# A change to a kernel

A Trainium2 kernel in raw Bass. Each change is traced through the code before it is run; then its result is given, and at the end why.

## The inputs

The reference program's inputs, by name, type and shape:

~~~text
x: float32 [8, 128, 512]
ctx_4096: float32 [8, 128, 512]
mask_BxSxS2_bk0: bool [8, 128, 128]
g_xattn: float32 [1]
g_ffn: float32 [1]
L0_xattn_position_bias: float32 [32, 128, 128]
L0_xattn_ln_weight: float32 [512]
L0_xattn_w_q: float32 [4096, 512]
L0_xattn_w_k: float32 [4096, 512]
L0_xattn_w_v: float32 [4096, 512]
L0_xattn_w_out: float32 [512, 4096]
L0_ffn_base_W: float32 [512, 512]
L0_ffn_base_b: float32 [512]
L0_ffn_router_W: float32 [15, 512]
L0_ffn_router_b: float32 [15]
L0_ffn_A: float32 [8, 16, 512]
L0_ffn_B: float32 [8, 512, 16]
L0_ffn_expert_map: int32 [15]
~~~

## The kernel

This version passes the check below. Parts that the changes do not touch are left out, as marked.

~~~python
from contextlib import ExitStack
import concourse.bass as bass
from concourse import mybir
F32 = mybir.dt.float32
F32R = mybir.dt.float32r
U8 = mybir.dt.uint8
I32 = mybir.dt.int32
ALU = mybir.AluOpType
ACT = mybir.ActivationFunctionType
AX = mybir.AxisListType
P = 128
B, S, D = 8, 128, 512
# ... lines 13 to 15 left out
BH = B // HALVES
TH = BH * S
G = H // 2
UNITS = 4 * G
JOBS = 2 * G
PLAIN = 2
NR, E, R = 15, 8, 16
ER = E * R
RW = ER + 16
LN_EPS = 1e-5
RMS_EPS = 1e-5
LORA_SCALE = 2.0
MASKED = 2.0 ** 100
B11, B21, B12, B22 = 0, 1, 2, 3
X_KEPT = {B11: 0, B21: 1, B22: 2}
T1, T2, T3, T4 = 0, 1, 2, 3
A11, A12, S1, S2, S3, S4, A22, A21 = range(8)
def build(nc, x, ctxT, mask, g_xattn, g_ffn, bias, lnw, wqk, wv, wo, baseT, base_b, loraR, router_b,
          lora_B, expert_map, qk_units, out):
    with ExitStack() as ctx:
        def psum(name, shape):
            return ctx.enter_context(nc.psum_tensor(name, shape, F32))
        def sem(name):
            return ctx.enter_context(nc.semaphore(name))
        def sb(name, shape, dt=F32):
            return ctx.enter_context(nc.sbuf_tensor(name, shape, dt))
        c_hi, c_lo = sb("c_hi", [P, 4, 2, TH], F32R), sb("c_lo", [P, 4, 2, TH], F32R)
        acc = sb("acc", [P, B, D])
        bias_sb = sb("bias_sb", [P, 2, S])
        maskneg = sb("maskneg", [P, B, S])
        mask8 = sb("mask8", [P, B, S], U8)
# ... lines 47 to 52 stand in the diff
        gate = sb("gate", [P, 2])
        tgate = sb("tgate", [P, 2])
        half_neg = sb("half_neg", [P, BH])
        bn6 = sb("bn6", [P, 2, BH, 6])
        mv = sb("mv", [P, 2, BH, 2])
        rstd_in, rstd = sb("rstd_in", [P, 2, BH]), sb("rstd", [P, 2, BH])
        rms_in, rms_r = sb("rms_in", [P, 2, BH]), sb("rms_r", [P, 2, BH])
        rb_bc = sb("rb_bc", [P, NR])
        emap = sb("emap", [P, NR], I32)
        emap_f = sb("emap_f", [P, NR])
        eidx = sb("eidx", [P, E], I32)
        eidx_f = sb("eidx_f", [P, E])
        onehot = sb("onehot", [P, E, NR])
        lg = sb("lg", [P, BH, NR])
        lmax, lsum, lrec = sb("lmax", [P, BH]), sb("lsum", [P, BH]), sb("lrec", [P, BH])
        le, probs = sb("le", [P, BH, NR]), sb("probs", [P, BH, NR])
        top8 = sb("top8", [P, BH, 8])
        rest = sb("rest", [P, BH, NR])
        chosen = sb("chosen", [P, BH, NR])
        we = sb("we", [P, BH, E])
        with ExitStack() as first_phase:
            def sb_a(name, shape, dt=F32):
                return first_phase.enter_context(nc.sbuf_tensor(name, shape, dt))
            t_hi, t_lo = sb_a("t_hi", [P, 4, 2, TH], F32R), sb_a("t_lo", [P, 4, 2, TH], F32R)
            x_hi, x_lo = sb_a("x_hi", [P, 3, 2, TH], F32R), sb_a("x_lo", [P, 3, 2, TH], F32R)
            stage = sb_a("stage", [P, 4, 2, TH])
            w_raw = sb_a("w_raw", [P, 2, 8, 2 * DH])
            w_hi, w_lo = sb_a("w_hi", [P, 2, 7, 2 * DH], F32R), sb_a("w_lo", [P, 2, 7, 2 * DH], F32R)
            U1 = sb_a("U1", [P, TH])
            U2 = sb_a("U2", [P, 2, TH])
# ... lines 83 to 87 left out
        V_hi, V_lo = sb("V_hi", [P, B, 2 * DH], F32R), sb("V_lo", [P, B, 2 * DH], F32R)
# ... lines 89 to 94 left out
        o_raw = sb("o_raw", [P, 2, D])
# ... lines 96 to 104 left out
        x_again = sb("x_again", [P, BH, D])
# ... lines 106 to 112 left out
        QP = psum("QP", [P, TH])
        Ob = psum("Ob", [P, D])
        ld_w0 = [sem("ld_w0a"), sem("ld_w0b")]
        ld_w = [sem("ld_w0"), sem("ld_w1")]
        ld_c = [[sem(f"ld_c{k}_{c}") for c in range(2)] for k in range(4)]
        ld_x = [sem("ld_xA"), sem("ld_xB")]
        ld_lnw, ld_mask, ld_gate, ld_small = sem("ld_lnw"), sem("ld_mask"), sem("ld_gate"), sem("ld_small")
        ld_bias = [sem("ld_bias0"), sem("ld_bias1")]
        ld_bb, ld_wv, ld_o = sem("ld_bb"), sem("ld_wv"), sem("ld_o")
        ld_qk = [sem("ld_qk0"), sem("ld_qk1")]
        ld_base, ld_lora, ld_loraB = sem("ld_base"), sem("ld_lora"), sem("ld_loraB")
        ld_x2 = [sem("ld_x2A"), sem("ld_x2B")]
        st = [sem(f"st{i}") for i in range(4)]
        stored = [sem("stored0"), sem("stored1")]
        ident_zero, ident_done, consts_done = sem("ident_zero"), sem("ident_done"), sem("consts_done")
        c_hi_done = [sem(f"c_hi_done{k}") for k in range(4)]
        c_lo_done = [sem(f"c_lo_done{k}") for k in range(4)]
        ct_done, xt_done = sem("ct_done"), sem("xt_done")
        t_hi_done = [sem(f"t_hi_done{k}") for k in range(4)]
        t_lo_done = [sem(f"t_lo_done{k}") for k in range(4)]
        w0_hi, w0_lo, plain_done = sem("w0_hi"), sem("w0_lo"), sem("plain_done")
        s_add, w1_hi, w1_lo, w2_hi, w2_lo = (sem(n) for n in ("s_add", "w1_hi", "w1_lo", "w2_hi", "w2_lo"))
        m_done = {i: sem(f"m{i}_done") for i in range(1, 8)}
        u1_done, u2_done, u3_done = sem("u1_done"), sem("u2_done"), sem("u3_done")
        c11_done, c12_done, c22_done = sem("c11_done"), sem("c12_done"), sem("c22_done")
        unit_hi_done = [sem(f"unit_hi_done{i}") for i in range(4)]
        unit_lo_done = [sem(f"unit_lo_done{i}") for i in range(4)]
        bn_done, stats_done, ms_done = sem("bn_done"), sem("stats_done"), sem("ms_done")
        rstd_done, rms_done = sem("rstd_done"), sem("rms_done")
        mean_done, scale_done, centred_done = sem("mean_done"), sem("scale_done"), sem("centred_done")
        hidden_done, xn_done, xt_psum, xev_done = (sem(n) for n in ("hidden_done", "xn_done", "xt_psum", "xev_done"))
# ... lines 144 to 149 stand in the diff
            "p_hi_done", "a_hi_done", "p_lo_done", "a_lo_done"))
        small_s_done, small_a_done, exp_done = sem("small_s_done"), sem("small_a_done"), sem("exp_done")
        bm_done, bms_done, a_rest_done = sem("bm_done"), sem("bms_done"), sem("a_rest_done")
        s_done, max_done, rinv_done, rscale_done, norm_done = (sem(n) for n in (
            "s_done", "max_done", "rinv_done", "rscale_done", "norm_done"))
        v_done, v_hi_done, v_lo_done = sem("v_done"), sem("v_hi_done"), sem("v_lo_done")
        o_done, acc_done = sem("o_done"), sem("acc_done")
        f_w_hi, f_w_lo = sem("f_w_hi"), sem("f_w_lo")
        f_u, f_x1, f_bn, f_mv = sem("f_u"), sem("f_x1"), sem("f_bn"), sem("f_mv")
        f_stat, f_rstd, f_y = sem("f_stat"), sem("f_rstd"), sem("f_y")
        f_yt, f_yhi, f_ylo = sem("f_yt"), sem("f_yhi"), sem("f_ylo")
        f_rl, f_lg, f_chain, f_exp = sem("f_rl"), sem("f_lg"), sem("f_chain"), sem("f_exp")
        f_hw, f_hwt, f_hwhi, f_hwlo = sem("f_hw"), sem("f_hwt"), sem("f_hwhi"), sem("f_hwlo")
        f_base, f_x1b, f_out, f_tb = sem("f_base"), sem("f_x1b"), sem("f_out"), sem("f_tb")
        block = ctx.enter_context(nc.Block())
        def reached(eng, s, n):
            if not isinstance(n, int) or n > 0:
                eng.wait_ge(s, n)
        def f32(ap):
            return ap.bitcast(F32)
        def tok(j):
            return slice(j * S, (j + 1) * S)
        def flat(t):
            names = "abcd"[:len(t.shape) - 1]
            return t.ap().rearrange(f"p {' '.join(names)} -> p ({' '.join(names)})")
        X = [flat(Sb)[:, 0:D], flat(Sb)[:, D:2 * D]]
        Y = flat(Ab)[:, 0:D]
        Z = [flat(Ab)[:, D:2 * D], Kb[:, :]]
        C11, C12, C22 = flat(Vb), Ob[:, :], Ob[:, :]
        xT_bank = QP[:, :]
# ... lines 180 to 209 left out
        late_banks = [Ob[:, :], flat(Vb), Ob[:, :], flat(Vb), QP[:, :], Kb[:, :], QP[:, :], Kb[:, :]]
        FIRST_LATE = 2 * UNITS - B
# ... lines 212 to 217 left out
        def _(sp):
# ... lines 219 to 231 left out
            def load_wo(g):
                reached(sp, wo_lo_done, g)
                sp.dma_start(o_raw[:, :, :], wo[g, :, :, :]).then_inc(ld_o, 16)
# ... lines 235 to 244 left out
            for h in range(HALVES):
                sp.dma_start(acc[:, BH * h:BH * h + BH, :], x[:, BH * h:BH * h + BH, :]).then_inc(ld_x[h], 16)
# ... lines 247 to 254 left out
            for n in range(JOBS + 1):
                if n + 2 < JOBS:
                    load_w(n + 2)
                if n == 14:
                    sp.wait_ge(xn_done, B)
# ... lines 260 to 276 left out
                    store(R22, n - 1)
                if n < JOBS:
                    store(R11, n)
                if n < PLAIN:
                    store(R21, n)
                    store(R12, n)
                elif n > PLAIN:
                    store(R21, n - 1)
                    store(R12, n - 1)
            def load_unit(t, parity):
                sp.wait_ge(scores_done, t - 1)
                sp.dma_start(f32(qk[:, parity, :, :]), qk_units[t, :, :, :]).then_inc(ld_qk[parity], 16)
            def group(g):
                first, last = (isinstance(g, int) and g == n for n in (0, G - 1))
                for s in range(4):
                    if first and s == 2:
                        for i in range(4):
                            sp.wait_ge(st[i], 16 * JOBS)
                    if not (last and s >= 2):
                        load_unit(4 * g + s + 2, s % 2)
                    if s == 2 and not (isinstance(g, int) and g >= G - 2):
                        load_wv(g + 2)
                    if s == 2 and isinstance(g, int) and g == G - 2:
                        sp.wait_ge(wv_lo_done, G)
                        sp.dma_start(v_raw[:, :, 0:RW], loraR).then_inc(ld_lora, 16)
                    if s == 2 and not last:
                        load_bias(g + 1, 0)
                    if s == 3 and not last:
                        load_wo(g + 1)
                        load_bias(g + 1, 1)
# ... lines 307 to 312 stand in the diff
            for g in range(2):
                group(g)
            with sp.Fori(2, G - 2) as g:
# ... lines 316 to 323 stand in the diff
            for done in stored:
                sp.wait_ge(done, 16 * (B // 2))
        @block.gpsimd
        def _(pool):
            pool.memset(ident[:, :], 0.0).then_inc(ident_zero, 1)
            pool.memset(half_neg[:, :], -0.5).then_inc(consts_done, 1)
            pool.iota(eidx[:, :], pattern=[[1, E]], base=0, channel_multiplier=0).then_inc(consts_done, 1)
            pool.wait_ge(ident_zero, 1)
            pool.affine_select(out=ident[:, :], in_=ident[:, :], compare_op=ALU.not_equal, fill=1.0,
                               base=0, pattern=[[-1, P]], channel_multiplier=1).then_inc(ident_done, 1)
            pool.wait_ge(consts_done, 2)
            def first_weights_lo(n):
                pool.wait_ge(w1_hi, J(n))
                pool.tensor_tensor(w_lo[:, n % 2, 0:5, :], w_raw[:, n % 2, 0:5, :], f32(w_hi[:, n % 2, 0:5, :]),
                                   ALU.subtract).then_inc(w1_lo, 1)
            def last_weights_lo(n):
                pool.wait_ge(w2_hi, J(n))
                pool.tensor_tensor(w_lo[:, n % 2, 5:7, :], w_raw[:, n % 2, 5:7, :], f32(w_hi[:, n % 2, 5:7, :]),
                                   ALU.subtract).then_inc(w2_lo, 1)
            def layernorm_root(h):
                pool.wait_ge(stats_done, 3 * h + 1)
                pool.tensor_tensor(rstd[:, h, :], rstd_in[:, h, :], half_neg[:, :], ALU.pow).then_inc(rstd_done, 1)
            def rms_root(h):
                pool.wait_ge(stats_done, 3 * h + 3)
                pool.tensor_tensor(rms_r[:, h, :], rms_in[:, h, :], half_neg[:, :], ALU.pow).then_inc(rms_done, 1)
            def x_sum_lo(k):
                pool.wait_ge(t_hi_done[k], 2)
                pool.tensor_tensor(t_lo[:, k, :, :], stage[:, xt_at[k], :, :], f32(t_hi[:, k, :, :]),
                                   ALU.subtract).then_inc(t_lo_done[k], 1)
            def split_wv_lo(g, q):
# ... lines 354 to 356 left out
            def split_wo_lo(g, q):
                pool.wait_ge(wo_hi_done, g + 1)
                pool.tensor_tensor(o_lo[:, q, :, :], o_raw[:, :, :], f32(o_hi[:, q, :, :]),
                                   ALU.subtract).then_inc(wo_lo_done, 1)
            def bias_and_mask(g, s):
# ... lines 362 to 365 left out
                if isinstance(g, int) and u == 0:
# ... lines 367 to 369 left out
                pool.tensor_tensor(bm[:, :, :], maskneg[:, half * BH:(half + 1) * BH, :],
                                   one.broadcast_to([P, BH, S]), ALU.add).then_inc(bm_done, 1)
# ... lines 372 to 380 left out
            def step(g, s, q):
                t = 4 * g + s
                first, last = (isinstance(g, int) and g == n for n in (0, G - 1))
                reached(pool, s_done, t)
                pool.wait_ge(small_s_done, t + 1)
                pool.wait_ge(bm_done, t + 1)
                pool.tensor_tensor(bms[:, :, :], bm[:, :, :], small_s[:, :, :], ALU.add).then_inc(bms_done, 1)
                if not (first and t < 2):
                    a_remainder(t - 2, ((s - 2) % 4) // 2, s % 2)
                if not (last and s == 3):
                    bias_and_mask(g + (s == 3), (s + 1) % 4)
                if s == 1 and not last:
                    split_wv_lo(g + 1, 1 - q)
                if s == 2:
                    split_wo_lo(g, q)
                if last and s < 2:
                    late_low(s, w_base_lo[:, 2 * s:2 * s + 2, :], base_raw[:, 2 * s:2 * s + 2, :],
                             w_base_hi[:, 2 * s:2 * s + 2, :])
                if last and s == 3:
                    late_low(2, v_lo[LORA_V][:, :, 0:RW], v_raw[:, :, 0:RW], v_hi[LORA_V][:, :, 0:RW])
# ... lines 401 to 416 left out
            for g in range(2):
                for s in range(4):
                    step(g, s, g)
            with pool.Fori(2, G - 2, 2) as g:
                for q in range(2):
                    for s in range(4):
                        step(g + q, s, q)
            for s in range(4):
                step(G - 2, s, 0)
            for s in range(4):
                step(G - 1, s, 1)
            def late_root(r):
                h, pair = r // 2, slice(2 * (r % 2), 2 * (r % 2) + 2)
                pool.wait_ge(f_stat, r + 1)
                pool.tensor_tensor(rstd[:, h, pair], rstd_in[:, h, pair], half_neg[:, 0:2], ALU.pow).then_inc(f_rstd, 1)
            a_remainder(UNITS - 2, 1, 0)
            late_root(0)
            late_root(1)
            late_low(3, w_loraB_lo[:, :], o_raw[:, 0, :], w_loraB_hi[:, :])
            a_remainder(UNITS - 1, 1, 1)
            pool.wait_ge(f_tb, 1)
            for j in range(B):
# ... lines 439 to 441 left out
                pool.wait_ge(f_x1, j + 1)
                reached(pool, f_out, j - 1)
                if j < 2:
                    pool.wait_ge(exp_done, UNITS)
                    pool.wait_ge(bms_done, UNITS)
                pool.tensor_tensor(x1b[j % 2], acc[:, j, :], row_bc[:, :], ALU.add).then_inc(f_x1b, 1)
        @block.scalar
        def _(act):
# ... lines 450 to 487 left out
            def snapshot_2(n):
                act.wait_ge(m_done[6], J(n))
                reached(act, c12_done, J(n) - 2)
                high(U2[:, n % 2, :], X[n % 2], u2_done)
            def snapshot_3(n):
                act.wait_ge(m_done[7], J(n))
                reached(act, c22_done, J(n) - 1)
                high(U3[:, :], X[n % 2], u3_done)
            def unit_hi(i, n, src):
                reached(act, st[i], 16 * n)
                high(unit_half(i, n, 0), by_batch(src), unit_hi_done[i])
            def plain_unit_hi(i, n):
                act.wait_ge(plain_done, 4 * n + i + 1)
                unit_hi(i, n, plain_bank[n][i])
            def c11_hi(n):
                act.wait_ge(c11_done, J(n))
                unit_hi(R11, n, C11)
            def c12_hi(n):
                act.wait_ge(c12_done, J(n))
                unit_hi(R12, n, C12)
            def c22_hi(n):
                act.wait_ge(c22_done, J(n))
                unit_hi(R22, n, C22)
            def c21_hi(n):
                act.wait_ge(m_done[4], J(n))
                unit_hi(R21, n, X[n % 2])
            def centred(j):
                h, i = j // BH, j % BH
                act.wait_ge(mean_done, h + 1)
                act.activation(acc[:, j, :], acc[:, j, :], ACT.Identity,
# ... lines 518 to 527 stand in the diff
                    for k in range(4):
                        act.wait_ge(c_lo_done[k], 2)
                    act.wait_ge(t_lo_done[T4], 1)
                act.activation(c_columns(stage, j), xT_bank.rearrange("p (c n) -> p c n", c=DC),
                               ACT.Copy).then_inc(xev_done, 1)
                high(x_columns(x_hi, j), x_columns_psum(j), x_hi_done)
            def x_sum_hi(k, m):
                act.wait_ge(xt_done, {T1: 1, T3: 2, T2: 3, T4: 4}[k])
                act.wait_ge(m_done[m], J(G - 1))
                high(t_hi[:, k, :, :], stage[:, xt_at[k], :, :], t_hi_done[k])
            def split_wv_hi(g, q):
                act.wait_ge(ld_wv, 16 * (g + 1))
                reached(act, v_done, 4 * g - 4)
# ... lines 541 to 546 stand in the diff
                act.wait_ge(scores_done, u + 1)
                reached(act, bms_done, u)
                if isinstance(u, int) and u == 0:
                    act.wait_ge(c12_done, J(JOBS - 1))
                act.activation(small_s[:, :, :], Sb[:, :, 1, :], ACT.Copy).then_inc(small_s_done, 1)
            def attention_hi(u, half, p):
                act.wait_ge(pv_done, u + 1)
                high(by_batch(A_hi[:, half, p, :]), Ab[:, :, 0, :], a_hi_done)
            def small_attention(u):
                reached(act, a_rest_done, u)
                act.activation(by_batch(small_a[:, :]), Ab[:, :, 1, :], ACT.Copy).then_inc(small_a_done, 1)
            def exponentials(u):
                act.wait_ge(max_done, u + 1)
                reached(act, norm_done, u)
                for i in range(BH):
                    last = act.activation(p_exp[:, i, :], s_sb[:, i, :], ACT.Exp, bias=negmax[:, i:i + 1],
                                          accum_out=rowsum[:, i:i + 1])
                last.then_inc(exp_done, 1)
            def probs_hi(u):
                act.wait_ge(pt_done, u + 1)
                reached(act, pv_done, u)
                high(P_hl[:, :, 0, :], by_batch(QP[:, :]), p_hi_done)
            def v_piece_hi(v, i):
                act.wait_ge(v_done, v + 1)
                if i % 2 == 0:
                    reached(act, pv_done, v - 2)
                high(V_hi[:, 2 * i:2 * i + 2, :], Vb[:, :, :], v_hi_done)
            def late_high(dst, src):
                high(dst, src, f_w_hi)
            def step(g, s, q):
                t = 4 * g + s
                first, last = (isinstance(g, int) and g == n for n in (0, G - 1))
                if not (first and t < 2):
                    attention_hi(t - 2, ((s - 2) % 4) // 2, s % 2)
                small_scores(t)
                if not (first and t < 2):
                    small_attention(t - 2)
                if not (first and t < 1):
                    probs_hi(t - 1)
                exponentials(t)
                if not (last and s == 3):
                    v_piece_hi(t + 1, (s + 1) % 4)
                if s == 0 and not last:
                    split_wv_hi(g + 1, 1 - q)
                if s == 1:
                    split_wo_hi(g, q)
                if last and s == 0:
                    act.wait_ge(ld_base, 16)
                if last and s < 2:
                    late_high(w_base_hi[:, 2 * s:2 * s + 2, :], base_raw[:, 2 * s:2 * s + 2, :])
                if last and s == 2:
                    act.wait_ge(ld_lora, 16)
                    late_high(v_hi[LORA_V][:, :, 0:RW], v_raw[:, :, 0:RW])
# ... lines 600 to 623 left out
            for n in range(PLAIN, JOBS + 1):
# ... lines 625 to 641 left out
                if 6 <= n < 6 + B:
# ... lines 643 to 651 left out
                if 4 <= n < 4 + B:
# ... lines 653 to 659 left out
                if n == 3:
                    act.wait_ge(ld_gate, 32)
                    act.activation(tgate[:, :], gate[:, :], ACT.Tanh).then_inc(tanh_done, 1)
                if n == 23:
                    split_wv_hi(0, 0)
                if G < n <= G + B:
                    hidden(n - G - 1)
            for g in range(2):
                for s in range(4):
                    step(g, s, g)
            with act.Fori(2, G - 2, 2) as g:
                for q in range(2):
                    for s in range(4):
                        step(g + q, s, q)
            for s in range(4):
                step(G - 2, s, 0)
            for s in range(4):
                step(G - 1, s, 1)
            def y_hi(j):
                act.wait_ge(f_yt, j + 1)
                if j == 0:
                    act.wait_ge(v_done, UNITS)
# ... lines 682 to 689 left out
            attention_hi(UNITS - 2, 1, 0)
            small_attention(UNITS - 2)
# ... lines 692 to 696 left out
            late_high(w_loraB_hi[:, :], o_raw[:, 0, :])
            probs_hi(UNITS - 1)
            route_exp(0)
            attention_hi(UNITS - 1, 1, 1)
            small_attention(UNITS - 1)
            hw_hi(0)
            for j in range(BH, B):
# ... lines 704 to 707 left out
        def _(dve):
# ... lines 709 to 731 left out
            def weight_sums(n):
                w = w_raw[:, n % 2, :, :]
                dve.wait_ge(ld_w[n % 2], 16 * ((n + 1) // 2))
                dve.tensor_tensor(w[:, S1, :], w[:, A21, :], w[:, A22, :], ALU.add).then_inc(s_add, 1)
# ... lines 736 to 743 left out
            def c11(n):
# ... lines 745 to 749 left out
                dve.tensor_tensor(C11, Y, U1[:, :], ALU.add).then_inc(c11_done, 1)
            def c22(n):
# ... lines 752 to 754 left out
                dve.tensor_tensor(C22, Z[n % 2], U3[:, :], ALU.add).then_inc(c22_done, 1)
            def c12(n):
# ... lines 757 to 759 left out
                dve.tensor_tensor(C12, Z[n % 2], U2[:, n % 2, :], ALU.add).then_inc(c12_done, 1)
# ... lines 761 to 763 left out
            def layernorm_stats(h):
                dve.wait_ge(ld_x[h], 16)
                for i in range(BH):
                    dve.bn_stats(bn6[:, h, i, :], acc[:, BH * h + i, :]).then_inc(bn_done, 1)
# ... lines 768 to 771 left out
                dve.tensor_scalar(rstd_in[:, h, :], mv[:, h, :, 1], LN_EPS, None, ALU.add).then_inc(stats_done, 1)
                dve.tensor_scalar(negmean[:, h, :], mv[:, h, :, 0], -1.0, None, ALU.mult).then_inc(mean_done, 1)
            def norm_scales(h):
                dve.wait_ge(rms_done, h + 1)
                dve.tensor_tensor(norm_scale[:, h, :], rstd[:, h, :], rms_r[:, h, :], ALU.mult).then_inc(scale_done, 1)
            def rms_stats(h):
                dve.wait_ge(rstd_done, h + 1)
                dve.tensor_tensor(rms_in[:, h, :], mv[:, h, :, 1], rstd[:, h, :], ALU.mult).then_inc(ms_done, 1)
                dve.wait_ge(ms_done, h + 1)
                dve.tensor_tensor(rms_in[:, h, :], rms_in[:, h, :], rstd[:, h, :], ALU.mult).then_inc(stats_done, 1)
                dve.wait_ge(stats_done, 3 * h + 2)
                dve.tensor_scalar(rms_in[:, h, :], rms_in[:, h, :], RMS_EPS, None, ALU.add).then_inc(stats_done, 1)
            def normed(j):
                h, i = j // BH, j % BH
                if j == 0:
                    dve.wait_ge(ld_lnw, 16)
                    dve.wait_ge(t_lo_done[T2], 1)
                if i == 0:
                    dve.wait_ge(scale_done, h + 1)
                dve.wait_ge(centred_done, j + 1)
                reached(dve, xt_psum, j - 3)
                dve.scalar_tensor_tensor(out=xn_at[j % BH], in0=acc[:, j, :], scalar=norm_scale[:, h, i:i + 1],
                                         in1=row_bc[:, :], op0=ALU.mult, op1=ALU.mult).then_inc(xn_done, 1)
            def x_tile_lo(j):
                dve.wait_ge(x_hi_done, j + 1)
                low(x_columns(x_lo, j), x_columns_psum(j), x_columns(x_hi, j), x_lo_done)
            def x_sum(k, a, b, before):
                dve.wait_ge(xev_done, B)
                reached(dve, xt_done, before)
                dve.tensor_tensor(stage[:, xt_at[k], :, :], stage[:, a, :, :], stage[:, b, :, :],
                                  ALU.subtract).then_inc(xt_done, 1)
# ... lines 803 to 808 stand in the diff
            def mask_negative():
                dve.tensor_scalar(maskneg[:, :, :], mask8[:, :, :], 1.0, MASKED, ALU.subtract,
                                  ALU.mult).then_inc(mask_done, 1)
            chained = [0]
            def tick(ins):
                chained[0] += 1
                ins.then_inc(f_chain, 1)
                dve.wait_ge(f_chain, chained[0])
            def gated_base_b():
                dve.wait_ge(ld_bb, 16)
                dve.wait_ge(tanh_done, 1)
                dve.tensor_scalar(row_bc[:, :], row_bc[:, :], tgate[:, 1:2], None, ALU.mult).then_inc(f_tb, 1)
            def router_constants():
                dve.wait_ge(ld_small, 32)
                dve.wait_ge(consts_done, 2)
                tick(dve.tensor_copy(emap_f[:, :], emap[:, :]))
                tick(dve.tensor_copy(eidx_f[:, :], eidx[:, :]))
                for e in range(E):
                    ins = dve.tensor_scalar(onehot[:, e, :], emap_f[:, :], eidx_f[:, e:e + 1], LORA_SCALE,
                                            ALU.is_equal, ALU.mult)
                tick(ins)
            def scores(u):
                reached(dve, exp_done, u)
                dve.wait_ge(bms_done, u + 1)
                dve.tensor_tensor(s_sb[:, :, :], Sb[:, :, 0, :], bms[:, :, :], ALU.add).then_inc(s_done, 1)
                dve.wait_ge(s_done, u + 1)
                dve.tensor_reduce(negmax[:, :], s_sb[:, :, :], AX.X, ALU.max, negate=True).then_inc(max_done, 1)
            def attention_lo(u, half, p):
                dve.wait_ge(a_rest_done, u + 1)
                dve.tensor_tensor(by_batch(A_lo[:, half, p, :]), Ab[:, :, 0, :], by_batch(a_rest[:, :]),
                                  ALU.add).then_inc(a_lo_done, 1)
            def normalise(u, half):
# ... lines 841 to 843 left out
                dve.tensor_tensor(rscale[:, :], rinv[:, :], valid[:, half * BH:(half + 1) * BH],
                                  ALU.mult).then_inc(rscale_done, 1)
                dve.wait_ge(rscale_done, u + 1)
                reached(dve, pt_done, u)
                scale = rscale[:, :].rearrange("p (b o) -> p b o", o=1).broadcast_to([P, BH, S])
                dve.tensor_tensor(p_norm[:, :, :], p_exp[:, :, :], scale, ALU.mult).then_inc(norm_done, 1)
# ... lines 850 to 855 left out
            def add_out(n, j, bank):
                dve.wait_ge(o_done, n + 1)
                dve.tensor_tensor(acc[:, j, :], bank[:, :], acc[:, j, :], ALU.add).then_inc(acc_done, 1)
            def step(g, s, q):
                t = 4 * g + s
                first, last = (isinstance(g, int) and g == n for n in (0, G - 1))
                if isinstance(g, int) and g == 0 and s == 3:
                    dve.wait_ge(hidden_done, B)
                if not first:
                    add_out(2 * t - 8, (2 * s) % B, Ob)
                scores(t)
                if not (first and t < 2):
                    attention_lo(t - 2, ((s - 2) % 4) // 2, s % 2)
                if not (first and t < 1):
                    probs_lo(t - 1)
                if not first:
                    add_out(2 * t - 7, (2 * s + 1) % B, Kb)
                if not (last and s == 3):
                    v_piece_lo(t + 1, (s + 1) % 4)
                normalise(t, s // 2)
# ... lines 876 to 905 left out
            for n in range(PLAIN, JOBS + 1):
# ... lines 907 to 914 left out
                    break
                if n == G:
                    x_sum_lo(T1)
                if PLAIN < n < JOBS - 1:
                    weight_sums(n + 1)
                if n > PLAIN:
                    unit_lo(R22, n - 1, C22)
                c11(n)
                unit_lo(R11, n, C11)
                if n == G:
                    x_sum_lo(T3)
                if n > PLAIN:
                    unit_lo(R21, n - 1, X[(n - 1) % 2])
                if 6 <= n < 6 + B:
                    x_tile_lo(n - 6)
                if n == 3:
                    layernorm_stats(0)
                if n == 4:
                    rms_stats(0)
                    layernorm_stats(1)
                if n == 5:
                    norm_scales(0)
                    rms_stats(1)
                if n == 6:
                    norm_scales(1)
                if 5 <= n < 5 + B:
                    normed(n - 5)
                if n == 14:
                    x_sum(T1, B12, B11, 0)
                    x_sum(T3, B22, B12, 1)
# ... lines 945 to 950 stand in the diff
                if n == 18:
                    gated_base_b()
                    router_constants()
# ... lines 954 to 985 stand in the diff
            def x1_stats(j):
                dve.wait_ge(f_bn, j + 1)
                dve.bn_aggr(mv[:, j // BH, j % BH, :], bn6[:, j // BH, j % BH, :]).then_inc(f_mv, 1)
            def x1_tile(j):
                x1(j)
                x1_spread(j)
            def x1_pair_stats(r):
                x1_stats(2 * r)
                x1_stats(2 * r + 1)
                dve.wait_ge(f_mv, 2 * r + 2)
                h, pair = r // 2, slice(2 * (r % 2), 2 * (r % 2) + 2)
                dve.tensor_scalar(rstd_in[:, h, pair], mv[:, h, pair, 1], LN_EPS, None, ALU.add).then_inc(f_stat, 1)
            def y(j):
                h, i = j // BH, j % BH
                if i % 2 == 0:
                    dve.wait_ge(f_rstd, j // 2 + 1)
                reached(dve, f_yt, j - 1)
                dve.tensor_scalar(y_ring[:, j % 2, :], acc[:, j, :], mv[:, h, i, 0:1], rstd[:, h, i:i + 1],
                                  ALU.subtract, ALU.mult).then_inc(f_y, 1)
            def y_lo(j):
                dve.wait_ge(f_yhi, j + 1)
                low(c_columns(c_lo, j), yT_bank[j % 2].rearrange("p (c n) -> p c n", c=DC),
                    c_columns(c_hi, j), f_ylo)
            def logits(h):
                for k in range(2):
                    dve.wait_ge(f_rl, 2 * h + k + 1)
                    bc = rb_bc[:, :].rearrange("p (a n) -> p a n", a=1).broadcast_to([P, 2, NR])
                    tick(dve.tensor_tensor(lg[:, 2 * k:2 * k + 2, :], RL[k][:, :, ER:ER + NR], bc, ALU.add))
                tick(dve.tensor_reduce(lmax[:, :], lg[:, :, :], AX.X, ALU.max))
                top = lmax[:, :].rearrange("p (b o) -> p b o", o=1).broadcast_to([P, BH, NR])
                dve.tensor_tensor(lg[:, :, :], lg[:, :, :], top, ALU.subtract).then_inc(f_lg, 1)
            def route(h):
                dve.wait_ge(f_exp, h + 1)
                tick(dve.tensor_reduce(lsum[:, :], le[:, :, :], AX.X, ALU.add))
                tick(dve.reciprocal(lrec[:, :], lsum[:, :]))
                inv = lrec[:, :].rearrange("p (b o) -> p b o", o=1).broadcast_to([P, BH, NR])
                tick(dve.tensor_tensor(probs[:, :, :], le[:, :, :], inv, ALU.mult))
# ... lines 1023 to 1031 left out
                tick(dve.tensor_tensor(picked, sel, one, ALU.mult))
                tick(dve.tensor_reduce(we[:, :, :], picked, AX.X, ALU.add))
                reached(dve, f_hwt, h)
                dve.wait_ge(pt_done, UNITS)
                for i in range(BH):
                    w = we[:, i, :].rearrange("p (e o) -> p e o", o=1).broadcast_to([P, E, R])
                    ins = dve.tensor_tensor(hw[:, i, :].rearrange("p (e r) -> p e r", e=E),
                                            RL[i // 2][:, i % 2, 0:ER].rearrange("p (e r) -> p e r", e=E), w, ALU.mult)
                ins.then_inc(f_hw, 1)
            def hw_lo(h):
                dve.wait_ge(f_hwhi, h + 1)
                low(hwT_lo, Kb[:, :], hwT_hi, f_hwlo)
            def result(j):
                dve.wait_ge(f_base, j + 1)
                dve.wait_ge(f_x1b, j + 1)
                reached(dve, stored[j % 2], 16 * (j // 2))
                dve.scalar_tensor_tensor(out=out_ring[j % 2], in0=base_bank[j % BH], scalar=tgate[:, 1:2],
                                         in1=x1b[j % 2], op0=ALU.mult, op1=ALU.add).then_inc(f_out, 1)
            x1_tile(0)
            x1_tile(1)
            x1_pair_stats(0)
            attention_lo(UNITS - 2, 1, 0)
            x1_tile(2)
            y(0)
            y(1)
            x1_tile(3)
            x1_pair_stats(1)
            y_lo(0)
            y_lo(1)
            y(2)
# ... lines 1062 to 1069 stand in the diff
            attention_lo(UNITS - 1, 1, 1)
            hw_lo(0)
            x1_tile(4)
            x1_tile(5)
            x1_pair_stats(2)
            x1_tile(6)
            y(4)
            y(5)
            x1_tile(7)
            x1_pair_stats(3)
            y_lo(4)
            y(6)
            y_lo(5)
            y(7)
            result(0)
            result(1)
            y_lo(6)
            y_lo(7)
            result(2)
            result(3)
            logits(1)
            route(1)
            hw_lo(1)
            for j in range(BH, B):
                result(j)
        @block.tensor
        def _(pe):
            def product(dst, w_hi, w_lo, m_hi, m_lo, start, stop):
                pe.matmul(dst, w_lo, m_hi, start=start, stop=False)
                pe.matmul(dst, w_hi, m_lo, start=False, stop=False)
# ... lines 1100 to 1112 left out
            def kept_ready(n):
                if n == G:
                    pe.wait_ge(x_lo_done, B)
# ... lines 1116 to 1184 left out
            def v_tile(v, g, i, k, q):
                if k == 0:
# ... lines 1187 to 1189 left out
                    if isinstance(v, int) and v == 0:
# ... lines 1191 to 1197 left out
            def out_tile(n, g, j, q, bank):
                late = isinstance(n, int) and n > FIRST_LATE
                if isinstance(n, int) and n == 0:
                    pe.wait_ge(unit_lo_done[R12], JOBS)
                if late:
                    reached(pe, f_x1, n - 1 - FIRST_LATE)
                else:
                    reached(pe, acc_done, n - 1)
# ... lines 1206 to 1214 left out
            def late_out(j):
                out_tile(FIRST_LATE + j, G - 1, j, 1, late_banks[j])
# ... lines 1217 to 1222 left out
            def scores(u, g, s):
# ... lines 1224 to 1226 left out
                if isinstance(u, int) and u == 0:
# ... lines 1228 to 1235 left out
            def apply_probs(u, half, p, v_pieces):
# ... lines 1237 to 1240 left out
                if isinstance(u, int) and u == 0:
# ... lines 1242 to 1247 left out
            def y_transpose(j):
                pe.wait_ge(f_y, j + 1)
                reached(pe, f_ylo, j - 1)
                if j == 0:
                    pe.wait_ge(p_lo_done, UNITS - 1)
                if j == 1:
                    pe.wait_ge(acc_done, FIRST_LATE)
                if j == BH:
                    pe.wait_ge(f_x1, B)
# ... lines 1257 to 1260 left out
            def step(g, s, q):
                t = 4 * g + s
                first, last = (isinstance(g, int) and g == n for n in (0, G - 1))
                scores(t, g, s)
                if last and s == 3:
                    out_tile(FIRST_LATE - 1, g - 1, 7, 1 - q, Kb[:, :])
                    transpose_probs(t - 1)
                    late_out(0)
                    pe.wait_ge(v_lo_done, UNITS)
                    late_out(1)
                    apply_probs(t - 1, 1, 0, 4 * g + 4)
                    late_out(2)
                    late_out(3)
                    y_transpose(0)
                    y_transpose(1)
                    return
                v, gv, i, qv = t + 1, g + (s == 3), (s + 1) % 4, 1 - q if s == 3 else q
                v_tile(v, gv, i, 0, qv)
                if not first:
                    out_tile(2 * t - 7, g - 1, 2 * s + 1, 1 - q, Kb[:, :])
                if not (first and t < 1):
                    transpose_probs(t - 1)
                v_tile(v, gv, i, 1, qv)
                if s == 3:
                    out_tile(2 * t - 6, g, 0, q, Ob[:, :])
                elif not first:
                    out_tile(2 * t - 6, g - 1, 2 * s + 2, 1 - q, Ob[:, :])
                if not (first and t < 1):
                    u_half, u_p = ((s - 1) % 4) // 2, (s - 1) % 2
                    u_g4 = 4 * (g if s > 0 else g - 1)
                    apply_probs(t - 1, u_half, u_p, u_g4 + 2 * u_half + 2)
            for n in range(PLAIN):
                plain(n)
            for n in range(PLAIN, JOBS):
# ... lines 1295 to 1303 left out
                if 5 <= n < 5 + B:
# ... lines 1305 to 1309 left out
            for g in range(2):
                for s in range(4):
                    step(g, s, g)
            with pe.Fori(2, G - 2, 2) as g:
                for q in range(2):
                    for s in range(4):
                        step(g + q, s, q)
            for s in range(4):
                step(G - 2, s, 0)
            for s in range(4):
                step(G - 1, s, 1)
            def lora_and_router(h, k):
                pe.wait_ge(f_w_lo, 3)
                reached(pe, f_hw, h)
                if h == 0:
                    pe.wait_ge(f_x1, BH)
# ... lines 1326 to 1333 left out
            def base(j):
                i = j % BH
                pe.wait_ge(f_w_lo, 2)
                if j == 0:
                    pe.wait_ge(s_done, UNITS)
                    pe.wait_ge(small_s_done, UNITS)
                if j == 2:
                    pe.wait_ge(a_lo_done, UNITS)
# ... lines 1342 to 1362 left out
            transpose_probs(UNITS - 1)
            base(0)
            apply_probs(UNITS - 1, 1, 1, UNITS)
            base(1)
            hw_transpose(0)
            pe.wait_ge(p_lo_done, UNITS)
            late_out(4)
            pe.wait_ge(f_hwlo, 1)
            for j in range(5, B):
# ... lines 1372 to 1395 left out
def kernel(x, ctx_4096, mask_BxSxS2_bk0, g_xattn, g_ffn, L0_xattn_position_bias, L0_xattn_ln_weight,
# ... lines 1397 to 1410 left out
    given = {
        "x": np.asarray(x).transpose(1, 0, 2),
        "ctxT": token_blocks(np.asarray(ctx_4096).reshape(B * S, D)),
# ... lines 1414 to 1433 left out
    args.append(nc.dram_tensor("qk_units", (UNITS, P, 2, 2 * TH), F32, kind="Internal").ap())
    args.append(nc.dram_tensor("out", (P, B, D), F32, kind="ExternalOutput").ap())
# ... lines 1436 to 1438 left out
~~~

## The check

Each version is built for the chip and then run in the instruction-level simulator with its race detector on. The run must end, and the outputs must be finite and agree with the reference within bounds. A version can fail by a data race, a semaphore race, a deadlock, NaN or inf, wrong values, a read of memory that it has not written, or a refusal by the build. The simulator fills memory that was never written with NaN and refuses most reads of bytes that still belong to an earlier tile. The race detector takes semaphore waits and drains, with what follows from them, as order. Queue order serves between TensorE's matmuls and transposes, except in the row-tile case below; on another engine it does not order a compute instruction's write after an earlier compute instruction's read, whatever the distance. It also counts as data races, when nothing orders them, two engines on one PSUM bank and 32-partition quadrant, reads included; two matmuls from different row tiles of one tiling mode into one bank and quadrant; and two Pool instructions in which different Q7 cores both read or both write the same 16 partitions, the cores being counted from each operand's start partition. A wait on an engine's compute instruction covers its earlier compute instructions. Most reads of SBUF or PSUM bytes last written under another tensor's name are refused, padding included.

## Change 1, to the kernel above

~~~diff
--- before.py
+++ after.py
@@ -47,6 +47,7 @@
         row_bc = sb("row_bc", [P, D])
         ident = sb("ident", [P, P])
         valid = sb("valid", [P, B])
+        gated_rstd = sb("gated_rstd", [P, 2, BH])
         negmean, norm_scale = sb("negmean", [P, 2, BH]), sb("norm_scale", [P, 2, BH])
         negmax, rowsum = sb("negmax", [P, BH]), sb("rowsum", [P, BH])
         rinv, rscale = sb("rinv", [P, BH]), sb("rscale", [P, BH])
@@ -144,6 +145,7 @@
         x_hi_done, x_lo_done = sem("x_hi_done"), sem("x_lo_done")
         tanh_done, mask_done, valid_done = sem("tanh_done"), sem("mask_done"), sem("valid_done")
         wv_hi_done, wv_lo_done = sem("wv_hi_done"), sem("wv_lo_done")
+        wo_gated, gated_done = sem("wo_gated"), sem("gated_done")
         wo_hi_done, wo_lo_done = sem("wo_hi_done"), sem("wo_lo_done")
         scores_done, pt_done, pv_done = sem("scores_done"), sem("pt_done"), sem("pv_done")
         p_hi_done, a_hi_done, p_lo_done, a_lo_done = (sem(n) for n in (
@@ -307,6 +309,9 @@
                     if s == 3 and last:
                         sp.wait_ge(wo_lo_done, G)
                         sp.dma_start(o_raw[:, 0, :], lora_B).then_inc(ld_loraB, 16)
+                    if isinstance(g, int) and g == G - 2 and s == 0:
+                        sp.wait_ge(f_u, BH)
+                        sp.dma_start(x_again[:, :, :], x[:, BH:B, :]).then_inc(ld_x2[1], 16)
                     if first and s == 3:
                         sp.dma_start(base_raw[:, :, :], baseT).then_inc(ld_base, 16)
                         sp.dma_start(x_again[:, :, :], x[:, 0:BH, :]).then_inc(ld_x2[0], 16)
@@ -316,8 +321,6 @@
                 group(g)
             for g in range(G - 2, G):
                 group(g)
-            sp.wait_ge(f_u, BH)
-            sp.dma_start(x_again[:, :, :], x[:, BH:B, :]).then_inc(ld_x2[1], 16)
             for j in range(B):
                 sp.wait_ge(f_out, j + 1)
                 sp.dma_start(out[:, j, :], out_ring[j % 2]).then_inc(stored[j % 2], 16)
@@ -518,10 +521,10 @@
                                bias=negmean[:, h, i:i + 1]).then_inc(centred_done, 1)
             def hidden(j):
                 h, i = j // BH, j % BH
-                act.wait_ge(rstd_done, h + 1)
+                act.wait_ge(gated_done, 1)
                 act.wait_ge(xn_done, j + 1)
                 act.activation(acc[:, j, :], acc[:, j, :], ACT.Identity,
-                               scale=rstd[:, h, i:i + 1]).then_inc(hidden_done, 1)
+                               scale=gated_rstd[:, h, i:i + 1]).then_inc(hidden_done, 1)
             def x_evict(j):
                 act.wait_ge(xt_psum, j + 1)
                 if j == 0:
@@ -541,6 +544,10 @@
                 high(v_hi[q][:, :, :], v_raw[:, :, :], wv_hi_done)
             def split_wo_hi(g, q):
                 act.wait_ge(ld_o, 16 * (g + 1))
+                act.wait_ge(tanh_done, 1)
+                act.activation(o_raw[:, :, :], o_raw[:, :, :], ACT.Identity,
+                               scale=tgate[:, 0:1]).then_inc(wo_gated, 1)
+                act.wait_ge(wo_gated, g + 1)
                 reached(act, o_done, 8 * g - 8)
                 high(o_hi[:, q, :, :], o_raw[:, :, :], wo_hi_done)
             def small_scores(u):
@@ -803,6 +810,11 @@
             def x_sum_lo(k):
                 dve.wait_ge(t_hi_done[k], 2)
                 low(t_lo[:, k, :, :], stage[:, xt_at[k], :, :], t_hi[:, k, :, :], t_lo_done[k])
+            def gated_scales():
+                dve.wait_ge(tanh_done, 1)
+                dve.wait_ge(rstd_done, 2)
+                dve.tensor_scalar(gated_rstd[:, :, :], rstd[:, :, :], tgate[:, 0:1], None,
+                                  ALU.mult).then_inc(gated_done, 1)
             def mask_valid():
                 dve.wait_ge(ld_mask, 16)
                 dve.tensor_reduce(valid[:, :], mask8[:, :, :], AX.X, ALU.max).then_inc(valid_done, 1)
@@ -945,6 +957,8 @@
                 if n == 15:
                     x_sum(T2, B22, B11, 2)
                     x_sum(T4, B21, B22, 3)
+                if n == 16:
+                    gated_scales()
                 if n == 17:
                     mask_valid()
                     mask_negative()
@@ -954,32 +968,31 @@
                 if n > PLAIN:
                     c12(n - 1)
                     unit_lo(R12, n - 1, C12)
-            for g in range(2):
-                for s in range(4):
-                    step(g, s, g)
+            def plus_x(j, added):
+                dve.wait_ge(ld_x2[j // BH], 16)
+                dve.wait_ge(acc_done, added)
+                dve.tensor_tensor(acc[:, j, :], acc[:, j, :], x_again[:, j % BH, :], ALU.add).then_inc(f_u, 1)
+            for s in range(4):
+                step(0, s, 0)
+            for s in range(4):
+                step(1, s, 1)
+                plus_x(s, s + 1)
+            dve.wait_ge(f_u, BH)
             with dve.Fori(2, G - 2, 2) as g:
                 for q in range(2):
                     for s in range(4):
                         step(g + q, s, q)
             for s in range(4):
+                dve.wait_ge(f_u, BH + s)
                 step(G - 2, s, 0)
-            def x_plus_gated(j):
-                dve.wait_ge(acc_done, 2 * UNITS - 2 * B + j + 1)
-                if j % BH == 0:
-                    dve.wait_ge(ld_x2[j // BH], 16)
-                    dve.wait_ge(tanh_done, 1)
-                dve.scalar_tensor_tensor(out=acc[:, j, :], in0=acc[:, j, :], scalar=tgate[:, 0:1],
-                                         in1=x_again[:, j % BH, :], op0=ALU.mult, op1=ALU.add).then_inc(f_u, 1)
+                plus_x(BH + s, (2 * G - 4) * BH + (B if s == 3 else BH + s + 1))
+            dve.wait_ge(f_u, B)
             for s in range(4):
                 step(G - 1, s, 1)
-                if s == 1:
-                    for j in range(BH):
-                        x_plus_gated(j)
             def x1(j):
                 dve.wait_ge(o_done, FIRST_LATE + j + 1)
-                dve.wait_ge(f_u, j + 1)
-                dve.scalar_tensor_tensor(out=acc[:, j, :], in0=late_banks[j], scalar=tgate[:, 0:1],
-                                         in1=acc[:, j, :], op0=ALU.mult, op1=ALU.add).then_inc(f_x1, 1)
+                dve.wait_ge(acc_done, FIRST_LATE - B + j + 1)
+                dve.tensor_tensor(acc[:, j, :], late_banks[j], acc[:, j, :], ALU.add).then_inc(f_x1, 1)
             def x1_spread(j):
                 dve.wait_ge(f_x1, j + 1)
                 dve.bn_stats(bn6[:, j // BH, j % BH, :], acc[:, j, :]).then_inc(f_bn, 1)
@@ -1062,8 +1075,6 @@
             y(3)
             y_lo(2)
             y_lo(3)
-            for j in range(BH, B):
-                x_plus_gated(j)
             probs_lo(UNITS - 1)
             logits(0)
             route(0)
~~~

### Trace

1. The hunks, in order.
   - `gated_rstd` [P,2,BH] F32 is a new SBUF tensor.
   - `wo_gated` and `gated_done` are new semaphores.
   - SP: the second `x_again` load (`ld_x2[1]`, after `f_u` >= BH) moves from after all groups to group G-2, s == 0.
   - ACT `hidden` waits `gated_done` and scales by `gated_rstd`.
   - ACT `split_wo_hi` scales `o_raw` in place by `tgate[:, 0:1]` and counts `wo_gated`.
   - DVE gains `gated_scales`, called at n == 16.
   - DVE `x_plus_gated` is replaced by `plus_x(j, added)`, called in groups 1 and G-2. `x1` becomes a plain add with a wait on `acc_done`.
   - DVE: the late loop over `x_plus_gated(BH..B-1)` goes.

2. Space and operands. `gated_rstd` costs 2*4*4 = 32 bytes a partition, which is small. `BH = B // HALVES`; two halves are loaded through `ld_x[h]`, and the tensors are [P,2,BH], so BH is 4. The two-operand adds and the [P,1] scalars are all in SBUF or PSUM, on ACT and DVE. `x1` has one PSUM input, `late_banks[j]`, which is within the one-PSUM-input limit the Trainium skill states for VectorE.

3. `gated_scales`. Is each input ready? `dve.wait_ge(tanh_done, 1)` covers `tgate`, written by ACT at n == 3. `rstd_done` >= 2 covers both halves of `rstd` from Pool. `hidden` waits `gated_done` >= 1, which covers `gated_rstd` under its own name, and also `xn_done`. Later writes to `rstd` in the late roots do not touch `gated_rstd`. G's value is not printed, so whether n == 16 comes before ACT's first `hidden` at n = G+1 cannot be settled from the printed lines.

4. `split_wo_hi`. Does scaling `o_raw` in place race? The load is covered by `ld_o` >= 16*(g+1), and `load_wo` waits `wo_lo_done` for the earlier Pool reader. The Identity activation counts `wo_gated` once per g, and `act.wait_ge(wo_gated, g + 1)` stands before the read by `high`. Pool reads after `wo_hi_done` >= g+1. For g = 0 the values are 1 and 1, and for g = G-1 they are G and G. The lora_B load waits `wo_lo_done` >= G. These accesses are ordered.

5. Algebra. Formerly x1 = tanh(gate)*(hidden + outputs) + x. Now `hidden` and `wo` carry the factor and x is added plainly. The weight is scaled before its high/low split, so the low part is taken from the scaled value too. That agrees up to rounding.

6. `plus_x` in group 1. Which adds have run? In `step`, `add_out(2 * t - 8, ...)` and `add_out(2 * t - 7, ...)` with t = 4+s give n = 2s and 2s+1, so 2s+2 adds have been issued after step(1,s). `plus_x(s, s + 1)` waits 1, 2, 3, 4 against 2, 4, 6, 8, and tile s is add n = s. The wait can be met and covers tile s. `ld_x2[0]` comes from SP group 0, s == 3. `hidden_done` >= B was waited in step(0,3). `dve.wait_ge(f_u, BH)` then orders these writes before `add_out(8, 0)` in group 2.

7. SP's moved load. `sp.wait_ge(f_u, BH)` at group G-2, s == 0 means that all four reads of `x_again` have finished. They belong to DVE group 1, which needs nothing from SP's group G-2. This closes both the overwrite and a cycle through SP.

8. `plus_x` in group G-2. How many adds exist there? `add_out` runs in groups 1 onwards, 8 per group, so groups 1 to G-3 give 8*(G-3) = 8G-24. In step(G-2,s), t = 4G-8+s, so n = 8G-24+2s and 8G-23+2s. After step(G-2,0) the count can be at most 8G-22. The call is `plus_x(BH + s, (2 * G - 4) * BH + (B if s == 3 else BH + s + 1))`. With BH = 4 and s = 0 the wait is 8G-16+5 = 8G-11, which is 11 adds short.

9. Does anything else raise `acc_done`? The only printed increment is in `add_out`, on DVE itself. The passing code fixes the scale: `FIRST_LATE = 2 * UNITS - B` = 8G-8, the last add in step(G-1,3) is n = 2*(4G-1)-7 = 8G-9, and PE waits `acc_done` >= FIRST_LATE in `y_transpose(1)`. PE's `reached(pe, acc_done, n - 1)` also treats it as one count per tile. The removed `x_plus_gated` waited 2*UNITS-2*B+j+1 = 8G-16+j+1 in group G-1, where 8G-16 is the count before that group. The new expression therefore uses the base of group G-1 inside group G-2.

10. Consequence. DVE stops in `dve.wait_ge(acc_done, added)` after step(G-2,0). Count 8G-11 would be reached by the add n = 8G-12, which is 2t-8 for t = 4G-2: step(G-1,2), behind the wait on the same queue. No other engine can lift it. `scores` of unit 4G-7 never runs on DVE, so the other engines run dry as well.

11. Remaining places. The waits on `f_u` would order tiles 4 to 7 before their next adds, had `plus_x` run. `x1` waits FIRST_LATE-B+j+1 = 8G-16+j+1, which is the last add to tile j. That is right, but never reached.

12. Weighing. Steps 2 to 7 leave no printed fault before group G-2; the open point in step 3 could only bring a hang earlier. The self-wait in step 8 holds on every schedule and for every G. The forecast is a hang, with DVE waiting on its own later adds.

Verdict before the run: it deadlocks (chance of passing: 3 in 100).

### Result

The version deadlocked.

~~~text
DeadlockException: Deadlock detected!
simulate(): machine quiescent with 6 timeline(s) still parked — deadlock:
  Core 0: DVE waits for an instruction of its own.
  The program has branches, so an instruction said to be still to come may never run.
  Core 0: DVE is stuck at I-4092 (TensorTensor, kernel.py:974): acc_done (Sem231) is 106 and must be >= 117. DVE I-4095 (TensorTensor, kernel.py:870) would add 1, but comes 2 instructions after this wait, on the same engine; 13 more instructions would add to it.
  Core 0: PL is stuck at I-958 (EventSemaphore, just before kernel.py:390): s_done (Sem222) is 57 and must be >= 58. DVE I-4098 (TensorTensor, kernel.py:845) would add 1, but comes 4 instructions after I-4092, where DVE is stuck; 6 more instructions would add to it.
  Core 0: ACT is stuck at I-2460 (EventSemaphore, just before kernel.py:569): max_done (Sem223) is 57 and must be >= 58. DVE I-4100 (TensorReduce, kernel.py:847) would add 1, but comes 5 instructions after I-4092, where DVE is stuck; 6 more instructions would add to it.
  Core 0: SP is stuck at I-529 (DMACopy, kernel.py:290): scores_done (Sem209) is 58 and must be >= 59. PE I-7522 (Matmult, kernel.py:1245) would add 1, but comes 25 instructions after I-7493, where PE is stuck; 5 more instructions would add to it.
  Core 0: PE is stuck at I-7493 (EventSemaphore, just before kernel.py:1109): acc_done (Sem231) is 106 and must be >= 107. DVE I-4095 (TensorTensor, kernel.py:870) would add 1, but comes 2 instructions after I-4092, where DVE is stuck; 13 more instructions would add to it.
~~~

## Trying a fix

Steps 8 to 10 found this fault. `acc_done` is 106 = 8G-22 with G = 16, while `added` is 117 = 8G-11. A repair needs the last add already issued to each tile: 101, 102, 103, then 112. Group 1's counts are right.

~~~diff
--- before.py
+++ after.py
@@ -986,5 +986,5 @@
                 dve.wait_ge(f_u, BH + s)
                 step(G - 2, s, 0)
-                plus_x(BH + s, (2 * G - 4) * BH + (B if s == 3 else BH + s + 1))
+                plus_x(BH + s, (2 * G - 8) * BH + (2 * B if s == 3 else BH + s + 1))
             dve.wait_ge(f_u, B)
             for s in range(4):
~~~

Tiles 4, 5 and 6 were last touched by adds 100, 101 and 102, so 101, 102 and 103 suffice. Tile 7 follows add 111 and waits 112, already issued. All four waits can be met after their steps, when 106, 108, 110 and 112 adds are issued. The waits on `f_u` order later adds to these tiles. The risk is the tail, which has not run and depends partly on left-out lines; rounding may also matter. Chance of passing: 88 in 100.

The patched version passed the check.

The run confirms that all four waits can be met and that the tail, the forecast's open risk, completes with values within bounds; the patched version was not run on a chip. The patch cures the fault: each wait counts exactly up to its tile's last add. It gives up no part of the change: the moved load and the early adds of x stay. No other printed place needs the same mend.

## Why change 1 failed

The code decides the case: a queue stopped at a wait never reaches the `add_out` behind it, and `add_out` is the only printed increment of `acc_done`. Before the change, `x_plus_gated(j)` stood after step(G-1,1) for the first four tiles and after the last step for the others. Its base, the count before group G-1, had been reached by then, and so had each tile's own count.

A chip would hang too (not run): the Trainium skill's page on debugging hangs lists unsatisfiable semaphore waits as a cause.

The trace in hindsight. The forecast of a hang was right, and step 8 decided it with the count that the message confirms. Step 10 named the waiting side correctly. Step 3 left open whether n == 16 comes before ACT's first `hidden`; G = 16 puts that at n = 17, and both runs pass that loop. Of step 11's waits only the first on `f_u`, at s == 0, was reached in the failing run; the patched version keeps them all and passes.

To carry over. When a kernel moves a counted wait to an earlier loop group on the engine that also raises the count, recount the increments issued by that point and compare them with the wait for each trip, since a wait above them can never be met when no other engine raises the count.
